# A change to a kernel

A Trainium2 kernel in raw Bass. Each change is traced through the code before it is run; then its result is given, and at the end why.

## The inputs

From the reference program:

~~~python
kernel_name = 'mk_recurrent_d1_jaxref_r4_062429'
_drawn_inputs = setup_inputs
def setup_inputs(seed: int=0):
    np.random.seed(seed)
    _w = jnp.asarray
    def _L0_attn_setup():
        import jax, jax.numpy as jnp
        import numpy as np
        DIM = 256
        NUM_HEADS = 16
        DIM_HEAD = DIM // NUM_HEADS
        NORM = DIM_HEAD ** (-0.5)
        key = jax.random.key(seed)
        k0, k1, k2, k3 = jax.random.split(key, 4)
        B, N = (2, 512)
        x = jax.random.normal(k0, (B, N, DIM), dtype=jnp.float32)
        Wq = jax.random.normal(k1, (NUM_HEADS, DIM_HEAD, DIM_HEAD), dtype=jnp.float32) * DIM_HEAD ** (-0.5)
        Wp = jax.random.normal(k2, (DIM, DIM), dtype=jnp.float32) * DIM ** (-0.5)
        bp = jax.random.normal(k3, (DIM,), dtype=jnp.float32) * 0.01
        return {'x': x, 'Wq': Wq, 'Wp': Wp, 'bp': bp}
    _L0_attn_in = _L0_attn_setup()
    def _L0_ffn_setup():
        import jax, jax.numpy as jnp
        import numpy as np
        import math
        BETA = 0.9
        THRESHOLD = 1.0
        NUM_STEPS = 5
        ALPHA = 2.0
        @jax.custom_vjp
        def spike_fn(u):
            return (u > 0).astype(u.dtype)
        def _spike_fwd(u):
            return (spike_fn(u), u)
        def _spike_bwd(u, g):
            s = jnp.pi / 2.0 * ALPHA * u
            return (g * (ALPHA / 2.0) / (1.0 + s * s),)
        spike_fn.defvjp(_spike_fwd, _spike_bwd)
        key = jax.random.key(seed)
        k1, k2, k3 = jax.random.split(key, 3)
        n_embd = 256
        x = jax.random.normal(k1, (4, 512, n_embd), dtype=jnp.float32)
        W_fc = jax.random.normal(k2, (4 * n_embd, n_embd), dtype=jnp.float32) / math.sqrt(n_embd)
        W_proj = jax.random.normal(k3, (n_embd, 4 * n_embd), dtype=jnp.float32) / math.sqrt(4 * n_embd)
        return {'x': x, 'W_fc': W_fc, 'W_proj': W_proj}
    _L0_ffn_in = _L0_ffn_setup()
    _d = {'L0_attn_x': _L0_attn_in['x'], 'L0_attn_Wq': _L0_attn_in['Wq'], 'L0_attn_Wp': _L0_attn_in['Wp'], 'L0_attn_bp': _L0_attn_in['bp'], 'L0_ffn_W_fc': _L0_ffn_in['W_fc'], 'L0_ffn_W_proj': _L0_ffn_in['W_proj']}
    _x0 = _d['L0_attn_x']
    _d['L0_attn_x'] = jax.random.normal(jax.random.fold_in(jax.random.key(seed), 1), (16, 1024, 256), dtype=_x0.dtype)
    del _x0
    return _d
def setup_inputs(seed=0):
    import zlib
    import numpy as np
    out = dict(_drawn_inputs(seed))
    spreads = {}
    factors = {'L0_attn_bp': 8.0}
    for name, (base, spread) in spreads.items():
        noise = np.random.default_rng([zlib.crc32(name.encode()), seed]).standard_normal(out[name].shape)
        drawn = base * np.exp(spread * noise) if base else spread * noise
        out[name] = jnp.asarray(drawn.astype(out[name].dtype))
    for name, factor in factors.items():
        out[name] = (out[name] * factor).astype(out[name].dtype)
    return out
~~~

## The kernel

This version passes the check below. Parts that the changes do not touch are left out, as marked.

~~~python
from contextlib import ExitStack
from concourse import mybir
FP32 = mybir.dt.float32
FP16 = mybir.dt.float16
BF16 = mybir.dt.bfloat16
INT32 = mybir.dt.int32
ALU = mybir.AluOpType
ACT = mybir.ActivationFunctionType
AX = mybir.AxisListType
B, N, D = 16, 1024, 256
H, DH = 16, 16
F = 4 * D
P = 128
TT = N // P
KD = D // P
KF = F // P
HALF = 512
NH = N // HALF
G = 4
NG = H // G
UNITS = NH * NG
STEPS = UNITS * TT
STRIP = P // G
ROUND = 2
LAG = 4
BLOCKS = {i: 1 for i in range(8)}
SHARE = [1] * 8
LAP = 2
BASES = (0, 64)
ROWS = 64 + 49
LN_EPS = 1e-5
BETA, THRESHOLD, SPIKE_STEPS = 0.9, 1.0, 5
QS = 1024.0
SCORE_SCALE = 4.0 / (QS * QS)
TWO_CROW = 0x6C006C00
CROW = 4096.0
SHIFT = 15.5
R2MAX = 130.0
XS = 1024.0
WS = 4096.0
HS = 64.0
RS = 1024.0
WMAX = 15.0
# ... lines 44 to 47 left out
        mem, spikes = np.float32(0), 0
        for _ in range(SPIKE_STEPS):
# ... lines 50 to 55 left out
        low, high = 0, int(np.float32(64.0).view(np.int32))
# ... lines 57 to 59 left out
        found.append(float(np.int32(high).view(np.float32)))
    return found
FC, Y, PROJ, XT, Q, C = "fc", "y", "proj", "xt", "q", "c"
COUNT = {FC: KF * NH, Y: TT // 2, PROJ: TT // 2, XT: KD * NH, Q: KD * NH, C: NH}
PREP = [(XT, k) for k in range(4)] + [(Q, k) for k in range(4)] + [(C, k) for k in range(2)]
TAIL = [(PROJ, k) for k in range(2, 4)]
BANK = {FC: [k % KF % 3 for k in range(16)], Y: [1, 2, 1, 2], PROJ: [2, 0, 2, 0], XT: [0, 0, 0, 0], Q: [2, 0, 1, 2], C: [1, 2]}
TERMS = ((0, 0), (0, 1), (1, 0))
PIECES = {FC: 6, Y: 48, PROJ: 12}
COLUMNS = {FC: 2, Y: 1, PROJ: 1}
PLAIN = {0: (Q, 0), 1: (Q, 1), 2: (Q, 2), 3: (Q, 3), 5: (C, 0), 6: (C, 1)}
def prep_groups(exact):
    return [group for group in PREP if not (exact and group[0] == C)]
def prep_bank(n):
    return n % 3
def stretches(first, last):
    return (0, 0, 22, 46, 64) if first else (0, 15, 30, 45, 60) if last else (0, 15, 32, 50, 64)
def streams(first, last):
    early = [[(0, FC, k) for k in range(1, 8)] + [(-1, PROJ, 2), (-1, PROJ, 3)],
             [(0, FC, k) for k in range(8)] + [(-1, PROJ, 2)]]
    second = [[(0, Y, 0), (0, FC, 8), (0, Y, 1)], [(-1, PROJ, 3), (0, Y, 1), (0, Y, 0)]]
    if first:
        early = [[], []]
        second = [[(0, Y, 0), (0, Y, 1), (0, FC, 8)], [(0, Y, 1), (0, Y, 0), None]]
    return [(early, [12] * 9), (second, [48, 48, 12] if first else [60, 48]),
            ([[(0, FC, k) for k in range(9, 16)] + [(0, PROJ, 0), (0, PROJ, 1)], [(0, FC, k) for k in range(8, 16)] + [(0, PROJ, 0)]], [12] * 9),
            ([[(0, Y, 2), None if last else (1, FC, 0), (0, Y, 3)], [(0, PROJ, 1), (0, Y, 3), (0, Y, 2)]], [60, 48])]
def slot_starts(begin, end, lengths):
    share = [SHARE[i % TT] for i in range(begin, end)]
    at, slot, starts = 0, begin, []
    for n, length in enumerate(lengths):
        goal = (at + length) / sum(lengths) * sum(share)
        upto = slot + 1
        while upto < end - (len(lengths) - n - 1) and sum(share[:upto - begin]) + SHARE[upto % TT] / 2 <= goal:
            upto += 1
        upto = end if n == len(lengths) - 1 else upto
        own = share[slot - begin:upto - begin]
        starts += [(at + length * sum(own[:i]) / sum(own), slot + i) for i in range(upto - slot)]
        at, slot = at + length, upto
    return starts
def plan(first, last, exact):
    slots, ends = [[] for _ in range(STEPS)], {}
    begins = stretches(first, last)
    for n, (pair, lengths) in enumerate(streams(first, last)):
        if not pair[0]:
            continue
        starts = slot_starts(begins[n], begins[n + 1], lengths)
        pieces = []
# ... lines 108 to 118 left out
        for at, rows, group, i in sorted(pieces):
# ... lines 120 to 128 left out
            if i == PIECES[kind] - 1 and later:
                ends[group] = slot + 0.99
        if last:
            continue
        whole = []
        if n == 1:
            whole = [(XT, k, (12 if first else 18) + k) for k in range(4)]
        if n == 2:
            at = [index for start, index in starts for half in range(9) if abs(start - 12 * half) < 1e-6]
            whole = [(kind, k, at[half]) for half, (kind, k) in PLAIN.items()]
        for kind, k, slot in whole:
            if not (exact and kind == C):
                slots[slot].append((1, kind, k, None, 0, True, True))
                ends[(1, kind, k)] = slot + 0.98
    if exact:
        for pieces in slots:
# ... lines 145 to 147 left out
        ends[group] = -1.0 + 0.1 * group[2]
    return ahead, slots, ends
def placed(first, last, at):
    usual, own = stretches(False, False), stretches(first, last)
    n = max(n for n in range(4) if usual[n] <= at)
    return own[n] + (at - usual[n]) * (own[n + 1] - own[n]) / (usual[n + 1] - usual[n])
# ... lines 154 to 161 left out
        self.pv_done = sem(f"{way}_pv_done")
        self.exp_done = sem(f"{way}_exp_done")
# ... lines 164 to 179 left out
        self.acct_set = sem(f"{way}_acct_set")
# ... lines 181 to 192 left out
        self.vones_set = sem(f"{way}_vones_set")
# ... lines 194 to 201 left out
def build(nc, x, wq_t, wq_e, wp_s, bp, wfc_t, wfc_rows, wproj_t, consts, q_scratch, c_scratch, q_own_scratch,
# ... lines 203 to 207 left out
    with ctx:
        def sb(name, shape, dtype):
            return ctx.enter_context(nc.sbuf_tensor(name, shape, dtype))
        def sem(name):
            return ctx.enter_context(nc.semaphore(name))
# ... lines 213 to 237 left out
        v_ones = sb("v_ones", [P, TT, H, STRIP], FP32)
        NE = 4 * ROUND
# ... lines 240 to 248 left out
        def halves(tensor):
            flat = tensor[:, :, :].rearrange("p a b -> p (a b)").bitcast(FP16)
            return flat.rearrange("p (s a b) -> p s a b", s=2, a=tensor.shape[1])
# ... lines 252 to 267 left out
        scores = [ctx.enter_context(nc.psum_tensor(f"scores{i}", [P, 2, HALF], FP32)) for i in range(2)]
        acc = ctx.enter_context(nc.psum_tensor("acc", [P, HALF], FP32))
        aux = [ctx.enter_context(nc.psum_tensor(f"aux{i}", [P, HALF], FP32)) for i in range(3)]
# ... lines 271 to 287 left out
        def wait(eng, semaphore, value):
            if not (isinstance(value, int) and value <= 0):
                eng.wait_ge(semaphore, value)
        def wait_apart(eng, semaphore, value):
            wait(eng, semaphore, value)
            eng.nop(nofuse=True)
# ... lines 294 to 297 left out
        def batches(eng, body):
            body(0, 0, True, False)
            with nc.Fori(1, B - LAP, LAP, engines=(eng.engine,), hint_back_edge=True) as b:
                for n in range(LAP):
                    body(b + n, (1 + n) % 2, False, False)
            body(B - 1, (B - 1) % 2, False, True)
# ... lines 304 to 366 left out
                def load_again(b, half):
                    wait(sp, s.out_done, b * 32 + 16 * half)
                    sp.dma_start(x_out[:, :, :], x_v[b, :, 4 * half:4 * half + 4, :]).then_inc(s.x_again, 16)
# ... lines 370 to 398 left out
                def body(b, parity, first, last):
                    if exact:
                        place_max(b)
                    elif last:
                        load_checks()
                    if not last:
                        load_x(b + 1)
                    if not first:
                        store_out(b - 1, 1)
                    load_again(b, 0)
                    if last:
                        if not exact:
                            collect_bound()
                        store_out(b, 0)
                        load_again(b, 1)
                        return
                    store_q(b + 1)
                    for g in range(NG - 1):
                        load_stack(b + 1, g)
                    store_out(b, 0)
                    load_again(b, 1)
                    load_stack(b + 1, NG - 1)
# ... lines 421 to 426 left out
        def _(pe):
            def run(s, exact):
# ... lines 429 to 454 left out
                def half_ready(b, kind, k):
                    return s.half_done[kind], b * COUNT[kind] + (k + 1 - (KF if kind == FC else 0))
                def whole_group(b, parity, kind, k, bank):
                    half = k // KF if kind == FC else k // 2
                    cols = slice(half * HALF, (half + 1) * HALF)
                    if kind == FC:
                        f = k % KF
                        for part in range(KD):
                            if exact:
                                ins = nc.tensor.matmul(bank[:, :], w_fc[:, part, f * P:(f + 1) * P], xn_t[parity][:, part, cols],
                                                       start=part == 0, stop=part == KD - 1)
                            else:
                                ins = product(bank[:, :], lambda x: w_fc16[:, x, part, f * P:(f + 1) * P],
                                              lambda x: xn_t16[parity][:, x, part, cols], part == 0, part == KD - 1)
                    elif kind == Y:
                        for t in range(2):
                            col = (2 * k + t) % 4 * P
                            for f in range(KF):
                                if t == 0:
                                    pe.wait_ge(s.h_set, b * 16 + (8 * half + f + 1))
                                ins = nc.tensor.matmul(bank[:, t * D:(t + 1) * D], h_t[:, f, col:col + P], w_proj[:, f, :],
                                                       start=f == 0, stop=f == KF - 1)
                    elif kind == PROJ:
                        pe.wait_ge(s.res_set, b * 8 + (4 * half + 4))
                        for t in range(2):
                            col = (2 * k + t) % 4 * P
                            for pair in range(2):
                                if exact:
                                    ins = nc.tensor.matmul(bank[:, t * D:(t + 1) * D], res[:, half, pair, col:col + P], w_p[:, pair, :],
                                                           start=pair == 0, stop=pair == 1)
                                else:
                                    ins = product(bank[:, t * D:(t + 1) * D], lambda x: res16[:, x, half, pair, col:col + P],
                                                  lambda x: w_p16[:, x, pair, :], pair == 0, pair == 1)
                    elif kind == XT:
                        chunk = k % 2
                        pe.wait_ge(s.xn_set, b * 8 + (4 * half + 4))
                        for t in range(4):
                            ins = nc.tensor.transpose(bank[:, t * P:(t + 1) * P],
                                                      x_tok[:, 4 * half + t, chunk * P:(chunk + 1) * P], ident)
                    elif kind == Q:
                        chunk = k % 2
                        pe.wait_ge(s.xnt_set, b * 4 + (k + 1))
                        if exact:
                            ins = nc.tensor.matmul(bank[:, :], w_q[:, chunk, :], xn_t[parity][:, chunk, cols], start=True, stop=True)
                        else:
                            ins = product(bank[:, :], lambda x: w_q16[:, x, chunk, :], lambda x: xn_t16[parity][:, x, chunk, cols])
                    else:
                        pe.wait_ge(s.sq_set, b * 4 + (2 * k + 2))
                        for chunk in range(KD):
                            ins = nc.tensor.matmul(bank[0:H, :], head_sum[:, chunk, :], q_sq[:, chunk, k * HALF:(k + 1) * HALF],
                                                   start=chunk == 0, stop=chunk == KD - 1)
                    ins.then_inc(s.pe_done[kind], 1)
                def pv(b, i):
                    unit, j = i // TT, i % TT
                    half, g = unit // NG, unit % NG
                    if j == 0:
                        wait(pe, s.acct_set, b * 8 + unit)
                        if half == 0:
                            pe.wait_ge(s.vones_set, b * 4 + (g + 1))
                    pe.wait_ge(s.exp_done, b * 128 + (2 * i + 2))
                    for n in range(G):
                        tile = (2 * i + n // 2) % NE
                        ins = nc.tensor.matmul(acc[STRIP * n:STRIP * (n + 1), :], v_ones[:, j, G * g + n, :],
                                               e[:, tile, n % 2, :], start=j == 0, stop=j == TT - 1)
                    ins.then_inc(s.pv_done, 1)
                def row_maxima(b):
                    for g in range(NG):
                        pe.wait_ge(s.stack_in[g], b * 64 + 64)
                    for i in range(H * TT):
                        head, t = i // TT, i % TT
                        base = BASES[head % 2]
                        if i >= 2:
                            pe.wait_ge(s.max_set, b * 129 + (i - 1))
                        for half in range(NH):
                            ins = nc.tensor.matmul(scores[i % 2][:, half, :],
                                                   q_rows[t // 4][base:base + DH, head // 2, t % 4 * P:(t % 4 + 1) * P],
                                                   q_rows[half][base:base + DH, head // 2, :], start=True, stop=True)
                        ins.then_inc(s.max_scored, 1)
                    pe.wait_ge(s.max_set, b * 129 + 128)
                    nc.tensor.transpose(scores[0][:, 0, 0:P], row_max[:, :, :].rearrange("p h t -> p (h t)"), ident) \
                        .then_inc(s.max_t, 1)
                    pe.wait_ge(s.max_in, b * 64 + 64)
                def score(bank, head, half, j):
# ... lines 538 to 543 left out
                    return nc.tensor.matmul(bank, pick_max[base:base + 33, :], q_rows[half][base:base + 33, at, :], start=False, stop=True)
                def score_tile(b, tile):
                    unit, j = tile // (2 * TT), tile // 2 % TT
                    half, g = unit // NG, unit % NG
                    if tile % (2 * TT) == 0 and half == 0 and not exact:
                        pe.wait_ge(s.stack_in[g], b * 224 + 224)
                    wait(pe, s.exp_done, b * 128 + (tile - 1))
                    for n in range(2):
                        ins = score(scores[tile % 2][:, n, :], G * g + 2 * (tile % 2) + n, half, j)
                    ins.then_inc(s.scored, 1)
# ... lines 554 to 575 left out
                def body(b, parity, first, last):
# ... lines 577 to 586 left out
                    def bank_free(group):
# ... lines 588 to 592 left out
                        return aux[bank]
                    def side(piece):
                        offset, kind, k, rows, i, begins, ends = piece
                        if begins and i == 0:
                            if first and not exact and (kind, k) == (Y, 0):
                                pe.wait_ge(proj_split, 2)
                            if first and not exact and (kind, k) == (PROJ, 0):
                                pe.wait_ge(wp_split, 2)
                            bank_free(piece[:3])
                        bank = aux[BANK[kind][k]]
                        if rows is None:
                            whole_group(b + offset, (parity + offset) % 2, kind, k, bank)
                            return
                        if ends and i == 0:
                            pe.wait_ge(*half_ready(b + offset, kind, k))
                        ins = half_piece(b + offset, (parity + offset) % 2, kind, k, rows, i, begins, ends, bank)
                        if ends and i == PIECES[kind] - 1:
                            ins.then_inc(s.pe_done[kind], 1)
                        if begins and i == PIECES[kind] - 1:
                            ins.then_inc(s.half_done[kind], 1)
                    if first and not exact:
                        pe.wait_ge(fc_split, 2)
                    for group in ahead:
                        bank = bank_free(group)
                        whole_group(b, parity, group[1], group[2], bank)
                    if first and not exact:
                        pe.wait_ge(wp_split, 3)
                    for i in range(STEPS):
                        for n in range(i - LAG, i - LAG + BLOCKS.get(i % TT, 0)):
                            if n >= 0:
                                pv(b, n)
                            elif not first:
                                pv(b - 1, STEPS + n)
                        if i % TT in BLOCKS:
                            score_tile(b, 2 * i)
                            if BLOCKS[i % TT] == 2:
                                score_tile(b, 2 * i + 1)
                        for piece in slots[i]:
                            side(piece)
                        if BLOCKS.get(i % TT) == 2:
                            score_tile(b, 2 * i + 2)
                        else:
                            score_tile(b, 2 * i + 1)
                batches(pe, body)
                for i in range(STEPS - LAG, STEPS):
                    pv(B - 1, i)
                for (kind, k), free in zip(TAIL, ((s.y_set, B * 4), (s.s_set, (B - 1) * 4 + 2))):
                    pe.wait_ge(*free)
                    whole_group(B - 1, (B - 1) % 2, kind, k, aux[BANK[kind][k]])
            run(bounded, False)
            in_general(pe, run)
        @block.scalar
        def _(act):
            def run(s, exact):
                def x_hi(k, bank):
                    chunk, half = k % 2, k // 2
                    act.wait_ge(s.pe_done[XT], k + 1)
                    nc.scalar.activation(xn_t16[0][:, 0, chunk, half * HALF:(half + 1) * HALF], bank[:, :], ACT.Copy,
                                         scale=XS).then_inc(s.xhi_set, 1)
                def tanh(b, k):
                    act.wait_ge(s.cnt_link, b * 20 + (k + 1) * 5)
                    nc.scalar.activation(y_sb[:, k % 2, :], cnt[:, k, :], ACT.Tanh, scale=0.5 / SPIKE_STEPS).then_inc(s.th_set, 1)
                if not exact:
                    act.wait_ge(wq_in, H * 16)
                    nc.scalar.activation(w_q16[:, 0, :, :], w_q[:, :, :], ACT.Copy, scale=WS).then_inc(wq_split, 1)
                if not exact:
                    for k in range(4):
                        x_hi(k, aux[prep_bank(k)])
                if not exact:
                    act.wait_ge(fc_staged, 16)
                    nc.scalar.activation(w_fc16[:, 0, :, :], fc_stage, ACT.Copy, scale=WS).then_inc(fc_split, 1)
                else:
                    act.wait_ge(folded, 2)
                    nc.scalar.activation(w_p[:, :, :], fold_bank, ACT.Copy).then_inc(fold_again, 1)
                def relu_ahead(k):
                    act.wait_ge(s.pe_done[FC], k + 1)
                    wait(act, s.h_set, k - 1)
                    nc.scalar.activation(r[:, k % 2, :], aux[BANK[FC][k]][:, :], ACT.Relu, scale=HS ** 0.5 / (XS * WS)).then_inc(s.relu_set, 1)
                if not exact:
                    act.wait_ge(folded, 1)
                    nc.scalar.activation(w_p16[:, 0, :, :], fold_bank, ACT.Copy, scale=WS).then_inc(wp_split, 1)
                    for k in range(KF):
                        relu_ahead(k)
                        if k == 1:
                            act.wait_ge(proj_staged, 16)
                            nc.scalar.activation(w_proj16[:, 0, :, :], proj_stage, ACT.Copy, scale=WS).then_inc(proj_split, 1)
                def body(b, parity, first, last):
                    tasks = [(0, 42), (1, 50)]
                    if not first:
                        tasks = [(-2, 8), (-1, 20)] + tasks
                    after = [(k, int(placed(first, last, at))) for k, at in tasks]
                    for i in range(STEPS):
                        for tile in range(2 * i, 2 * i + 2):
                            act.wait_ge(s.scored, b * 128 + (tile + 1))
                            wait(act, s.pv_done, b * 64 + (i - NE // 2 + 1))
                            nc.scalar.activation(e[:, tile % NE, :, :], scores[tile % 2][:, :, :], ACT.Exp,
                                                 scale=4.0 if exact else SCORE_SCALE).then_inc(s.exp_done, 1)
                        for k, at in after:
                            if at == i:
                                tanh(b - (k < 0), k % 4)
                batches(act, body)
                for k in range(2, 4):
                    tanh(B - 1, k)
            run(bounded, False)
            in_general(act, run)
        @block.vector
        def _(dve):
# ... lines 700 to 707 left out
            def run(s, exact):
                def ln_stats(b, t):
                    if t == 0:
                        dve.wait_ge(s.x_in, b * 16 + 16)
                        wait(dve, s.xn_set, b * 8)
                    nc.vector.bn_stats(stats[:, t, :], x_tok[:, t, :]).then_inc(s.stat_set, 1)
                    if t == TT - 1:
                        wait_apart(dve, s.rstd_set, b)
                        wait_apart(dve, s.stat_set, b * 8 + 8)
                        for u in range(TT):
                            nc.vector.bn_aggr(mean_var[:, u, :], stats[:, u, :]).then_inc(s.aggr_set, 1)
                def ln_apply(b, t):
                    dve.wait_ge(s.rstd_set, b + 1)
                    nc.vector.tensor_scalar(x_tok[:, t, :], x_tok[:, t, :], mean_var[:, t, 0:1], rstd[:, t:t + 1],
# ... lines 722 to 777 left out
                def relu(b, k, bank, ahead):
                    if not ahead:
                        dve.wait_ge(s.pe_done[FC], b * 16 + (k + 1))
                        wait(dve, s.h_set, b * 16 + (k - 1))
                        nc.vector.tensor_scalar(r[:, k % 2, :], bank[:, :], 0.0, 1.0 if exact else HS ** 0.5 / (XS * WS),
                                                ALU.max, ALU.mult).then_inc(s.relu_set, 1)
                    if exact:
                        return
                    wait(dve, s.pe_done[Y], b * 4 + (2 * (k // KF)))
                    dve.wait_ge(s.relu_set, b * 16 + (k + 1))
                    nc.vector.scalar_tensor_tensor(h_t16[:, 0, k % KF, :], bank[:, :], HS ** 0.5 / (XS * WS), r[:, k % 2, :],
                                                   ALU.mult, ALU.mult).then_inc(s.hhi_set, 1)
                def spikes(b, k, levels):
                    if levels[0] == 0:
                        dve.wait_ge(s.y_set, b * 4 + (k + 1))
                    link = b * 20 + k * 5
                    for n in levels:
# ... lines 795 to 798 left out
                        nc.vector.scalar_tensor_tensor(cnt[:, k, :], y_sb[:, k % 2, :], thresholds[n], cnt[:, k, :],
                                                       ALU.is_ge, ALU.add).then_inc(s.cnt_link, 1)
                def gate(b, k):
                    dve.wait_ge(s.th_set, b * 4 + (k + 1))
                    nc.vector.scalar_tensor_tensor(cnt[:, k, :], y_sb[:, k % 2, :], 1.0, cnt[:, k, :], ALU.add, ALU.mult).then_inc(s.gate_set, 1)
                def take_sums(b, unit):
                    wait(dve, s.scaled_set, b * 8 + unit)
                    if unit % 2 == 0:
                        wait(dve, s.res_set, b * 8 + unit)
                    dve.wait_ge(s.pv_done, b * 64 + (unit + 1) * TT)
                    nc.vector.transpose(acc_t[:, :, :].rearrange("p c r -> p (c r)"), acc[:, :]).then_inc(s.acct_set, 1)
                def normalise(b, unit):
                    own, sums = (slice(DH, STRIP), 0) if unit % 2 else (slice(0, DH), DH)
                    dve.wait_ge(s.acct_set, b * 8 + (unit + 1))
                    nc.vector.reciprocal(recip[:, :, :], acc_t[:, :, sums:sums + 1]).then_inc(s.recip_set, 1)
                    dve.wait_ge(s.recip_set, b * 8 + (unit + 1))
                    nc.vector.tensor_tensor(scaled_t[:, :, own], acc_t[:, :, own],
                                            recip[:, :, :].broadcast_to((P, HALF // STRIP, DH)), ALU.mult).then_inc(s.scaled_set, 1)
                def split_sums(b, pair):
                    wait(dve, s.pe_done[PROJ], (b - 1) * 4 + (2 * (pair // 2) + 2))
                    dve.wait_ge(s.scaled_set, b * 8 + (2 * pair + 2))
                    if exact:
# ... lines 821 to 834 left out
                def add_bias(b, k, bank):
                    dve.wait_ge(s.pe_done[PROJ], b * 4 + (k + 1))
                    wait(dve, s.comb_set, b * 4 + k)
                    for t in range(2):
                        here = slice(t * D, (t + 1) * D)
# ... lines 840 to 854 left out
                def row_maxima(b):
                    wait(dve, s.max_t, b)
                    for i in range(H * TT):
                        dve.wait_ge(s.max_scored, b * 128 + (i + 1))
                        nc.vector.tensor_reduce(row_max[:, i // TT, i % TT:i % TT + 1],
                                                scores[i % 2][:, :, :].rearrange("p a n -> p (a n)"), AX.X, ALU.max) \
                            .then_inc(s.max_set, 1)
                    dve.wait_ge(s.max_t, b + 1)
                    wait(dve, s.max_out, b * 16)
                    nc.vector.tensor_scalar(row_max_t, scores[0][:, 0, 0:P], -1.0, None, ALU.mult).then_inc(s.max_set, 1)
# ... lines 865 to 916 left out
                def body(b, parity, first, last):
# ... lines 918 to 920 left out
                    tasks = []
                    def usual(at):
                        return placed(first, last, at)
                    for (offset, kind, k), at in ends.items():
# ... lines 925 to 935 left out
                        if kind == C:
                            tasks.append((at, c_rows, (b + 1, k, bank)))
                    if not first:
                        for k in range(2, 4):
                            tasks.append((0.001 * k, y_out, (b - 1, k, aux[BANK[Y][k]])))
                        tasks += [(usual(at), task, args) for at, task, args in (
                            (0.9, spikes, (b - 1, 2, (0, 1))), (5.4, spikes, (b - 1, 2, (2, 3, 4))), (10.5, gate, (b - 1, 2)),
                            (16.2, spikes, (b - 1, 3, (0, 1))), (17.7, spikes, (b - 1, 3, (2, 3, 4))), (22.6, gate, (b - 1, 3)),
                            (15.6, combine, (b - 1, 2)), (23.6, combine, (b - 1, 3)))]
                    tasks += [(usual(at), task, args) for at, task, args in (
                        (37.3, spikes, (b, 0, (0, 1))), (39.4, spikes, (b, 0, (2, 3, 4))), (45.3, gate, (b, 0)),
                        (41.3, spikes, (b, 1, (0, 1))), (45.6, spikes, (b, 1, (2, 3, 4))), (52.5, gate, (b, 1)),
                        (50.6, combine, (b, 0)), (53.0, combine, (b, 1)))]
                    if last:
                        for k in range(2, 4):
                            tasks.append((60.5 + (k - 2), spikes, (b, k, range(SPIKE_STEPS))))
                    if not last:
                        stats_at, apply_at = (2.3, 7.6) if first else (7.2, 12.6)
                        for t in range(TT):
                            tasks.append((stats_at + 0.5 * t, ln_stats, (b + 1, t)))
                            tasks.append((apply_at + 0.5 * t, ln_apply, (b + 1, t)))
                    elif not exact:
                        tasks.append((usual(28.0), reduce_bounds, ()))
                        tasks.append((usual(39.0), set_flag, ()))
                    if first and not exact:
                        tasks.append((-0.85, split_fold, ()))
                        tasks.append((-0.65, split_lo, (w_proj16, proj_stage, proj_split)))
                    for unit in range(-1, UNITS - 1):
                        of, which = (b, unit) if unit >= 0 else (b - 1, UNITS - 1)
                        at = TT * unit + TT + LAG - 1 + 0.42
                        if unit >= 0 or not first:
                            tasks.append((at, take_sums, (of, which)))
                            tasks.append((at + 0.01, normalise, (of, which)))
                            if which % 2:
                                wait_for = 2.9 if unit == 1 else 0.6
                                tasks.append((at + wait_for, split_sums, (of, which // 2)))
                                tasks.append((at + wait_for + 0.01, turn_sums, (of, which // 2)))
                    for _, task, args in sorted(tasks, key=lambda task: task[0]):
                        task(*args)
                batches(dve, body)
                for k in range(2, 4):
# ... lines 977 to 987 left out
        def _(pool):
            nc.gpsimd.memset(v_ones[:, :, :, :], 1.0).then_inc(v_set, 1)
            pool.wait_ge(v_set, 1)
            nc.gpsimd.memset(key_row[1], TWO_CROW).then_inc(v_set, 1)
            pool.wait_ge(v_set, 2)
            def run(s, exact):
                def inv_std(b):
                    wait(pool, s.xn_set, b * 8)
                    wait_apart(pool, s.aggr_set, b * 8 + 8)
                    nc.gpsimd.tensor_scalar(var_eps[:, :], mean_var[:, :, 1], LN_EPS, None, ALU.add).then_inc(s.veps_set, 1)
                    pool.wait_ge(s.veps_set, b + 1)
                    nc.gpsimd.tensor_tensor(rstd[:, :], var_eps[:, :], minus_half[:, :], ALU.pow).then_inc(s.rstd_set, 1)
                def square_q(b, k):
                    chunk, half = k % 2, k // 2
                    cols = slice(half * HALF, (half + 1) * HALF)
                    pool.wait_ge(s.qhi_set, b * 4 + (k + 1))
                    wait(pool, s.pe_done[C], b * 2)
                    nc.gpsimd.tensor_tensor(q_sq[:, chunk, cols], q_hi[:, chunk, cols], q_hi[:, chunk, cols], ALU.mult).then_inc(s.sq_set, 1)
                def place_v(b, g):
                    wait(pool, s.pv_done, (b - 1) * 64 + (NG + g + 1) * TT)
                    wait_apart(pool, s.xn_set, b * 8 + 8)
                    at = 16 * (g % 2)
                    nc.gpsimd.tensor_copy(v_ones[:, :, G * g:G * g + G, at:at + DH],
                                          x_tok[:, :, G * g * DH:(G * g + G) * DH].rearrange("p t (h e) -> p t h e", h=G)).then_inc(s.vones_set, 1)
                def square_h(b, k):
                    f = k % KF
                    pool.wait_ge(s.relu_set, b * 16 + (k + 1))
                    wait(pool, s.pe_done[Y], b * 4 + (2 * (k // KF)))
                    tile = r[:, k % 2, :]
                    if exact:
                        nc.gpsimd.tensor_tensor(h_t[:, f, :], tile, tile, ALU.mult).then_inc(s.h_set, 1)
                        return
                    wait(pool, s.h_set, b * 16 + k)
                    nc.gpsimd.tensor_tensor(r_squared[:, :], tile, tile, ALU.mult).then_inc(s.rsq_set, 1)
                    pool.wait_ge(s.hhi_set, b * 16 + (k + 1))
                    pool.wait_ge(s.rsq_set, b * 16 + (k + 1))
                    nc.gpsimd.tensor_tensor(h_t16[:, 1, f, :], r_squared[:, :], h_t16[:, 0, f, :], ALU.subtract).then_inc(s.h_set, 1)
                def square_weights():
                    pool.wait_ge(checks_in, 2 * 16)
                    pool.wait_ge(s.q_out, B * 64)
                    pool.wait_ge(s.sq_set, B * 4)
                    for squares, w in ((fc_rows[:, :, :], fc_rows[:, :, :]), (proj_again[:, :, :], proj_again[:, :, :]),
                                       (wq_squares, w_q[:, :, :].rearrange("p k f -> p (k f)"))):
                        nc.gpsimd.tensor_tensor(squares, w, w, ALU.mult).then_inc(squared, 1)
                pool.wait_ge(w_set, 3)
                inv_std(0)
                if not exact:
# ... lines 1035 to 1038 left out
                def body(b, parity, first, last):
                    _, _, ends = plan(first, last, exact)
                    tasks = []
                    for (offset, kind, k), at in ends.items():
                        if kind == FC:
                            tasks.append((at, square_h, (b, k)))
                        if kind == Q and not exact:
                            tasks.append((at, square_q, (b + 1, k)))
                    if not last:
                        tasks.append((6.2 if first else 11.2, inv_std, (b + 1,)))
                        tasks += [(TT * (NG + g + 1) + LAG - 1 + 0.42, place_v, (b + 1, g)) for g in range(NG)]
                    elif not exact:
                        tasks.append((placed(first, last, 18.0), square_weights, ()))
                    for _, task, args in sorted(tasks, key=lambda task: task[0]):
                        task(*args)
                batches(pool, body)
            run(bounded, False)
            in_general(pool, run)
def kernel(L0_attn_x, L0_attn_Wq, L0_attn_Wp, L0_attn_bp, L0_ffn_W_fc, L0_ffn_W_proj):
# ... lines 1058 to 1077 left out
    args = {k: nc.dram_tensor(k, v.shape, FP32, kind="ExternalInput").ap() for k, v in arrays.items()}
    q_scratch = nc.dram_tensor("q_scratch", (H, 2, DH, N), FP16, kind="Internal").ap()
    c_scratch = nc.dram_tensor("c_scratch", (H, N), FP16, kind="Internal").ap()
    q_own_scratch = nc.dram_tensor("q_own_scratch", (H, DH, N), FP32, kind="Internal").ap()
    max_scratch = nc.dram_tensor("max_scratch", (P, P), FP32, kind="Internal").ap()
    bound_scratch = nc.dram_tensor("bound_scratch", (P, 1), FP32, kind="Internal").ap()
    out = nc.dram_tensor("out", (B, N, D), FP32, kind="ExternalOutput").ap()
# ... lines 1085 to 1089 left out
~~~

## The check

Each version is built for the chip and then run in the instruction-level simulator with its race detector on. The run must end, and the outputs must be finite and agree with the reference within bounds. A version can fail by a data race, a semaphore race, a deadlock, NaN or inf, wrong values, a read of memory that it has not written, or a refusal by the build. The simulator fills memory that was never written with NaN and refuses most reads of bytes that still belong to an earlier tile.

## Change 1, to the kernel above

~~~diff
--- before.py
+++ after.py
@@ -22,9 +22,9 @@
 STEPS = UNITS * TT
 STRIP = P // G
 ROUND = 2
-LAG = 4
-BLOCKS = {i: 1 for i in range(8)}
-SHARE = [1] * 8
+LAG = 7
+BLOCKS = {0: 3, 3: 4, 7: 3, 10: 3, 13: 3}
+TURNS = [(2 * TT * unit + at, length) for unit in range(UNITS) for at, length in BLOCKS.items()]
 LAP = 2
 BASES = (0, 64)
 ROWS = 64 + 49
@@ -63,17 +63,17 @@
 COUNT = {FC: KF * NH, Y: TT // 2, PROJ: TT // 2, XT: KD * NH, Q: KD * NH, C: NH}
 PREP = [(XT, k) for k in range(4)] + [(Q, k) for k in range(4)] + [(C, k) for k in range(2)]
 TAIL = [(PROJ, k) for k in range(2, 4)]
-BANK = {FC: [k % KF % 3 for k in range(16)], Y: [1, 2, 1, 2], PROJ: [2, 0, 2, 0], XT: [0, 0, 0, 0], Q: [2, 0, 1, 2], C: [1, 2]}
+BANK = {FC: [k % KF % 3 for k in range(16)], Y: [1, 2, 1, 2], PROJ: [2, 0, 2, 0], XT: [0, 0, 2, 0], Q: [1, 2, 0, 1], C: [2, 0]}
 TERMS = ((0, 0), (0, 1), (1, 0))
 PIECES = {FC: 6, Y: 48, PROJ: 12}
 COLUMNS = {FC: 2, Y: 1, PROJ: 1}
-PLAIN = {0: (Q, 0), 1: (Q, 1), 2: (Q, 2), 3: (Q, 3), 5: (C, 0), 6: (C, 1)}
+PLAIN = [(XT, 2), (XT, 3), (Q, 0), (Q, 1), (Q, 2), (Q, 3), (C, 0), (C, 1)]
 def prep_groups(exact):
     return [group for group in PREP if not (exact and group[0] == C)]
 def prep_bank(n):
     return n % 3
 def stretches(first, last):
-    return (0, 0, 22, 46, 64) if first else (0, 15, 30, 45, 60) if last else (0, 15, 32, 50, 64)
+    return (0, 0, 12, 29, 40) if first else (0, 9, 18, 27, 36) if last else (0, 9, 20, 30, 40)
 def streams(first, last):
     early = [[(0, FC, k) for k in range(1, 8)] + [(-1, PROJ, 2), (-1, PROJ, 3)],
              [(0, FC, k) for k in range(8)] + [(-1, PROJ, 2)]]
@@ -85,20 +85,14 @@
             ([[(0, FC, k) for k in range(9, 16)] + [(0, PROJ, 0), (0, PROJ, 1)], [(0, FC, k) for k in range(8, 16)] + [(0, PROJ, 0)]], [12] * 9),
             ([[(0, Y, 2), None if last else (1, FC, 0), (0, Y, 3)], [(0, PROJ, 1), (0, Y, 3), (0, Y, 2)]], [60, 48])]
 def slot_starts(begin, end, lengths):
-    share = [SHARE[i % TT] for i in range(begin, end)]
     at, slot, starts = 0, begin, []
     for n, length in enumerate(lengths):
-        goal = (at + length) / sum(lengths) * sum(share)
-        upto = slot + 1
-        while upto < end - (len(lengths) - n - 1) and sum(share[:upto - begin]) + SHARE[upto % TT] / 2 <= goal:
-            upto += 1
-        upto = end if n == len(lengths) - 1 else upto
-        own = share[slot - begin:upto - begin]
-        starts += [(at + length * sum(own[:i]) / sum(own), slot + i) for i in range(upto - slot)]
+        upto = max(slot + 1, begin + round((at + length) / sum(lengths) * (end - begin)))
+        starts += [(at + length * i / (upto - slot), slot + i) for i in range(upto - slot)]
         at, slot = at + length, upto
     return starts
 def plan(first, last, exact):
-    slots, ends = [[] for _ in range(STEPS)], {}
+    slots, ends = [[] for _ in TURNS], {}
     begins = stretches(first, last)
     for n, (pair, lengths) in enumerate(streams(first, last)):
         if not pair[0]:
@@ -132,10 +126,10 @@
             continue
         whole = []
         if n == 1:
-            whole = [(XT, k, (12 if first else 18) + k) for k in range(4)]
+            whole = [(XT, k, (8 if first else 11) + k) for k in range(2)]
         if n == 2:
             at = [index for start, index in starts for half in range(9) if abs(start - 12 * half) < 1e-6]
-            whole = [(kind, k, at[half]) for half, (kind, k) in PLAIN.items()]
+            whole = [(kind, k, at[half]) for half, (kind, k) in enumerate(PLAIN)]
         for kind, k, slot in whole:
             if not (exact and kind == C):
                 slots[slot].append((1, kind, k, None, 0, True, True))
@@ -504,19 +498,24 @@
                             ins = nc.tensor.matmul(bank[0:H, :], head_sum[:, chunk, :], q_sq[:, chunk, k * HALF:(k + 1) * HALF],
                                                    start=chunk == 0, stop=chunk == KD - 1)
                     ins.then_inc(s.pe_done[kind], 1)
-                def pv(b, i):
-                    unit, j = i // TT, i % TT
-                    half, g = unit // NG, unit % NG
-                    if j == 0:
-                        wait(pe, s.acct_set, b * 8 + unit)
-                        if half == 0:
-                            pe.wait_ge(s.vones_set, b * 4 + (g + 1))
-                    pe.wait_ge(s.exp_done, b * 128 + (2 * i + 2))
-                    for n in range(G):
-                        tile = (2 * i + n // 2) % NE
-                        ins = nc.tensor.matmul(acc[STRIP * n:STRIP * (n + 1), :], v_ones[:, j, G * g + n, :],
-                                               e[:, tile, n % 2, :], start=j == 0, stop=j == TT - 1)
-                    ins.then_inc(s.pv_done, 1)
+                def sums(b, at, upto):
+                    while at < upto:
+                        step, low = at // 2, at % 2
+                        high = 2 if at // 2 == (at + 1) // 2 and at + 1 < upto else low + 1
+                        unit, j = step // TT, step % TT
+                        half, g = unit // NG, unit % NG
+                        if j == 0 and low == 0:
+                            wait(pe, s.acct_set, b * 8 + unit)
+                            if half == 0:
+                                pe.wait_ge(s.vones_set, b * 4 + (g + 1))
+                        pe.wait_ge(s.exp_done, b * 128 + (2 * step + 2))
+                        cols = slice(low * HALF // 2, high * HALF // 2)
+                        for n in range(G):
+                            tile = (2 * step + n // 2) % NE
+                            ins = nc.tensor.matmul(acc[STRIP * n:STRIP * (n + 1), cols], v_ones[:, j, G * g + n, :], e[:, tile, n % 2, cols],
+                                                   start=j == 0 and low == 0, stop=j == TT - 1 and high == 2)
+                        ins.then_inc(s.pv_done, high - low)
+                        at += high - low
                 def row_maxima(b):
                     for g in range(NG):
                         pe.wait_ge(s.stack_in[g], b * 64 + 64)
@@ -617,25 +616,23 @@
                         whole_group(b, parity, group[1], group[2], bank)
                     if first and not exact:
                         pe.wait_ge(wp_split, 3)
-                    for i in range(STEPS):
-                        for n in range(i - LAG, i - LAG + BLOCKS.get(i % TT, 0)):
-                            if n >= 0:
-                                pv(b, n)
-                            elif not first:
-                                pv(b - 1, STEPS + n)
-                        if i % TT in BLOCKS:
-                            score_tile(b, 2 * i)
-                            if BLOCKS[i % TT] == 2:
-                                score_tile(b, 2 * i + 1)
-                        for piece in slots[i]:
+                    for (at, length), pieces in zip(TURNS, slots):
+                        if at >= LAG:
+                            sums(b, at - LAG, at - LAG + length)
+                        elif not first:
+                            sums(b - 1, 2 * STEPS + at - LAG, 2 * STEPS + at - LAG + length)
+                        score_tile(b, at)
+                        score_tile(b, at + 1)
+                        early = len(pieces) if length == 3 else len(pieces) * 3 // 5
+                        for piece in pieces[:early]:
                             side(piece)
-                        if BLOCKS.get(i % TT) == 2:
-                            score_tile(b, 2 * i + 2)
-                        else:
-                            score_tile(b, 2 * i + 1)
+                        score_tile(b, at + 2)
+                        for piece in pieces[early:]:
+                            side(piece)
+                        if length == 4:
+                            score_tile(b, at + 3)
                 batches(pe, body)
-                for i in range(STEPS - LAG, STEPS):
-                    pv(B - 1, i)
+                sums(B - 1, 2 * STEPS - LAG, 2 * STEPS)
                 for (kind, k), free in zip(TAIL, ((s.y_set, B * 4), (s.s_set, (B - 1) * 4 + 2))):
                     pe.wait_ge(*free)
                     whole_group(B - 1, (B - 1) % 2, kind, k, aux[BANK[kind][k]])
@@ -677,18 +674,18 @@
                             act.wait_ge(proj_staged, 16)
                             nc.scalar.activation(w_proj16[:, 0, :, :], proj_stage, ACT.Copy, scale=WS).then_inc(proj_split, 1)
                 def body(b, parity, first, last):
-                    tasks = [(0, 42), (1, 50)]
+                    tasks = [(0, 27), (1, 33)]
                     if not first:
-                        tasks = [(-2, 8), (-1, 20)] + tasks
-                    after = [(k, int(placed(first, last, at))) for k, at in tasks]
-                    for i in range(STEPS):
-                        for tile in range(2 * i, 2 * i + 2):
+                        tasks = [(-2, 4), (-1, 17)] + tasks
+                    after = [(k, int(placed(first, last, turn))) for k, turn in tasks]
+                    for turn, (at, length) in enumerate(TURNS):
+                        for tile in range(at, at + length):
                             act.wait_ge(s.scored, b * 128 + (tile + 1))
-                            wait(act, s.pv_done, b * 64 + (i - NE // 2 + 1))
+                            wait(act, s.pv_done, b * 128 + (2 * ((tile - NE) // 2) + 2))
                             nc.scalar.activation(e[:, tile % NE, :, :], scores[tile % 2][:, :, :], ACT.Exp,
                                                  scale=4.0 if exact else SCORE_SCALE).then_inc(s.exp_done, 1)
-                        for k, at in after:
-                            if at == i:
+                        for k, when in after:
+                            if when == turn:
                                 tanh(b - (k < 0), k % 4)
                 batches(act, body)
                 for k in range(2, 4):
@@ -805,7 +802,7 @@
                     wait(dve, s.scaled_set, b * 8 + unit)
                     if unit % 2 == 0:
                         wait(dve, s.res_set, b * 8 + unit)
-                    dve.wait_ge(s.pv_done, b * 64 + (unit + 1) * TT)
+                    dve.wait_ge(s.pv_done, b * 128 + (unit + 1) * 2 * TT)
                     nc.vector.transpose(acc_t[:, :, :].rearrange("p c r -> p (c r)"), acc[:, :]).then_inc(s.acct_set, 1)
                 def normalise(b, unit):
                     own, sums = (slice(DH, STRIP), 0) if unit % 2 else (slice(0, DH), DH)
@@ -939,35 +936,35 @@
                         for k in range(2, 4):
                             tasks.append((0.001 * k, y_out, (b - 1, k, aux[BANK[Y][k]])))
                         tasks += [(usual(at), task, args) for at, task, args in (
-                            (0.9, spikes, (b - 1, 2, (0, 1))), (5.4, spikes, (b - 1, 2, (2, 3, 4))), (10.5, gate, (b - 1, 2)),
-                            (16.2, spikes, (b - 1, 3, (0, 1))), (17.7, spikes, (b - 1, 3, (2, 3, 4))), (22.6, gate, (b - 1, 3)),
-                            (15.6, combine, (b - 1, 2)), (23.6, combine, (b - 1, 3)))]
+                            (0.3, spikes, (b - 1, 2, (0, 1))), (3.3, spikes, (b - 1, 2, (2, 3, 4))), (5.6, gate, (b - 1, 2)),
+                            (14.6, spikes, (b - 1, 3, (0, 1))), (15.6, spikes, (b - 1, 3, (2, 3, 4))), (18.6, gate, (b - 1, 3)),
+                            (9.6, combine, (b - 1, 2)), (19.2, combine, (b - 1, 3)))]
                     tasks += [(usual(at), task, args) for at, task, args in (
-                        (37.3, spikes, (b, 0, (0, 1))), (39.4, spikes, (b, 0, (2, 3, 4))), (45.3, gate, (b, 0)),
-                        (41.3, spikes, (b, 1, (0, 1))), (45.6, spikes, (b, 1, (2, 3, 4))), (52.5, gate, (b, 1)),
-                        (50.6, combine, (b, 0)), (53.0, combine, (b, 1)))]
+                        (25.3, spikes, (b, 0, (0, 1))), (26.6, spikes, (b, 0, (2, 3, 4))), (28.6, gate, (b, 0)),
+                        (31.9, spikes, (b, 1, (0, 1))), (32.6, spikes, (b, 1, (2, 3, 4))), (34.6, gate, (b, 1)),
+                        (30.4, combine, (b, 0)), (35.2, combine, (b, 1)))]
                     if last:
                         for k in range(2, 4):
-                            tasks.append((60.5 + (k - 2), spikes, (b, k, range(SPIKE_STEPS))))
+                            tasks.append((36.6 + (k - 2), spikes, (b, k, range(SPIKE_STEPS))))
                     if not last:
-                        stats_at, apply_at = (2.3, 7.6) if first else (7.2, 12.6)
+                        (stats_at, stats_by), (apply_at, apply_by) = ((2.0, 0.4), (5.4, 0.35)) if first else ((4.4, 0.55), (9.3, 0.5))
                         for t in range(TT):
-                            tasks.append((stats_at + 0.5 * t, ln_stats, (b + 1, t)))
-                            tasks.append((apply_at + 0.5 * t, ln_apply, (b + 1, t)))
+                            tasks.append((stats_at + stats_by * t, ln_stats, (b + 1, t)))
+                            tasks.append((apply_at + apply_by * t, ln_apply, (b + 1, t)))
                     elif not exact:
-                        tasks.append((usual(28.0), reduce_bounds, ()))
-                        tasks.append((usual(39.0), set_flag, ()))
+                        tasks.append((usual(17.0), reduce_bounds, ()))
+                        tasks.append((usual(24.0), set_flag, ()))
                     if first and not exact:
                         tasks.append((-0.85, split_fold, ()))
                         tasks.append((-0.65, split_lo, (w_proj16, proj_stage, proj_split)))
                     for unit in range(-1, UNITS - 1):
                         of, which = (b, unit) if unit >= 0 else (b - 1, UNITS - 1)
-                        at = TT * unit + TT + LAG - 1 + 0.42
+                        at = len(BLOCKS) * (unit + 1) + 1.4
                         if unit >= 0 or not first:
                             tasks.append((at, take_sums, (of, which)))
                             tasks.append((at + 0.01, normalise, (of, which)))
                             if which % 2:
-                                wait_for = 2.9 if unit == 1 else 0.6
+                                wait_for = {-1: 1.1, 1: 0.8, 3: 3.0, 5: 0.6}[unit]
                                 tasks.append((at + wait_for, split_sums, (of, which // 2)))
                                 tasks.append((at + wait_for + 0.01, turn_sums, (of, which // 2)))
                     for _, task, args in sorted(tasks, key=lambda task: task[0]):
@@ -1004,7 +1001,7 @@
                     wait(pool, s.pe_done[C], b * 2)
                     nc.gpsimd.tensor_tensor(q_sq[:, chunk, cols], q_hi[:, chunk, cols], q_hi[:, chunk, cols], ALU.mult).then_inc(s.sq_set, 1)
                 def place_v(b, g):
-                    wait(pool, s.pv_done, (b - 1) * 64 + (NG + g + 1) * TT)
+                    wait(pool, s.pv_done, (b - 1) * 128 + (NG + g + 1) * 2 * TT)
                     wait_apart(pool, s.xn_set, b * 8 + 8)
                     at = 16 * (g % 2)
                     nc.gpsimd.tensor_copy(v_ones[:, :, G * g:G * g + G, at:at + DH],
@@ -1045,10 +1042,10 @@
                         if kind == Q and not exact:
                             tasks.append((at, square_q, (b + 1, k)))
                     if not last:
-                        tasks.append((6.2 if first else 11.2, inv_std, (b + 1,)))
-                        tasks += [(TT * (NG + g + 1) + LAG - 1 + 0.42, place_v, (b + 1, g)) for g in range(NG)]
+                        tasks.append((5.0 if first else 8.6, inv_std, (b + 1,)))
+                        tasks += [(len(BLOCKS) * (NG + g + 1) + 1.4, place_v, (b + 1, g)) for g in range(NG)]
                     elif not exact:
-                        tasks.append((placed(first, last, 18.0), square_weights, ()))
+                        tasks.append((placed(first, last, 11.0), square_weights, ()))
                     for _, task, args in sorted(tasks, key=lambda task: task[0]):
                         task(*args)
                 batches(pool, body)
~~~

### Trace

1. The diff, in order.
   - Constants: `LAG` becomes 7 half-steps. `BLOCKS` becomes turns of 3, 4, 3, 3 and 3 score tiles, and `TURNS` is new.
   - `BANK` changes for XT, Q and C, and `PLAIN` becomes a list that now holds XT 2 and 3. `stretches`, `slot_starts` and `plan` are recounted in turns.
   - PE: `pv` becomes `sums`, which may do half of the columns of `acc` and raises `pv_done` by 1 or 2. The turn loop is rewritten.
   - ACT: the exp loop and the tanh turns. DVE, Pool: task times, and waits on `pv_done` scaled from 64 to 128 per batch.

2. Turn arithmetic. The lengths sum to 3+4+3+3+3 = 16 = 2*TT, so 8 units give 40 turns and 128 tiles. `at` within a unit is 0, 3, 7, 10, 13. `stretches` ends at 40, or 36 for the last batch, which leaves turns 36 to 39 with no pieces. `zip(TURNS, slots)` pairs 40 with 40.

3. Does `sums` cover each half exactly once? At `at` = 0 (not first) it runs halves 121..123 of b-1; at `at` = 3, 124..127; at `at` = 7, 0..2 of b. The last turn, `at` = 125, runs 118..120. The tail `sums(B-1, 121, 128)` does the rest. In 0..2: index 0 gives low 0, high 2 and +2; index 2 gives step 1, low 0, high 1 and +1. The next turn starts at 3: step 1, low 1, high 2. Every half is done once, and a unit raises the count by 16.

4. PSUM flags. Could `start=j == 0 and low == 0` wipe or miss a half? A start on columns 0:256 would clear the bits of the whole bank in that quadrant, per the Trainium skill's PSUM page, and the second half would then find clear bits and overwrite. In practice unit u begins at turn 5u+2 with index 16u and does both halves at once, with start over all 512 columns. Strips of 32 partitions are separate quadrants. Later split pieces accumulate on set bits. Values are sound.

5. `acc` handover. Unit u-1 ends in turn 5u+1 (`at` = 16u+3, halves 16u-4..16u-1). `take_sums` waits `b * 128 + (unit + 1) * 2 * TT`, a count reached only by the final half. The next unit's first matmul waits `acct_set` at b*8+u. The increment sits on the last of four matmuls, and the TensorE page says matmuls complete in program order. This handover is ordered both ways.

6. The `e` ring. NE = 8. `exp` of tile t waits for 2*((t-8)//2)+2 halves, the whole step that reads slot t%8. Tile 8 needs 2 and tile 9 needs 2; tile 10 needs 4. Turn `at` = 7 leaves pv_done at 3 and covers tiles 7..9. Turn `at` = 10 leaves 6, and its tiles 10..12 need at most 6. Turn `at` = 3 of a later batch leaves b*128, and tile 6 needs (6-8)//2 = -1, that is b*128. The last turn leaves 121, while tile 127 needs 120. No exp waits for a later turn, and none overwrites unread data.

7. PE waits on exp. `sums` needs tiles up to 2*step+1. For `at` = 3, length 4 in b-1, that is tile 127, already scored. For `at` = 19 the largest half is 15, step 7, tile 15, scored in the turn before. `score_tile(at + 1)` needs exps only through `at`-1. No cycle between PE and ACT.

8. Bank rotation in stretch 2. At half h, FC 9+h begins and FC 8+h ends, so one bank is spare: h=0 uses 0,1 and XT2 takes 2; h=1 uses 1,2 and XT3 takes 0; h=2 uses 2,0 and Q0 takes 1; h=3 spare 2, Q1; h=4 spare 0, Q2; h=5 spare 1, Q3; h=6 spare 2, C0; h=7 (FC15 in 1, PROJ0 in 2) spare 0, C1. The new tables match all eight. XT0 and XT1 use bank 0 at slots 11 and 12, after PROJ3 (slots 9 to 10) and before FC8 (about slot 13 or 14). In the first batch they use slots 8 and 9 with FC8 at 11. The body of `bank_free` is left out, so its exact waits are not judged.

9. `slot_starts`. Nine lengths over 10 slots round to ends 1, 2, 3, 4, 6, 7, 8, 9, 10, so `at[half]` exists for all eight entries. First batch: 17 slots. Stretch 1 first gives ends 5, 11, 12. No list index runs out.

10. LayerNorm chain. Usual: stats 4.4 to 8.25, Pool `inv_std` 8.6, apply 9.3 to 12.8; t=3 is at 10.8, before XT0 at 11. First: stats to 4.8, `inv_std` 5.0, apply 5.4 to 7.85, XT at 8. XT2 comes at slot 20 or later.

11. Spike chain, is any tanh placed before its spikes? Usual: spikes 3.3, tanh turn 4, gate 5.6; 15.6, 17, 18.6; 26.6, 27, 28.6; 32.6, 33, 34.6. First through `placed`: tanh 0 at 23, spikes 23.22; tanh runs after the exps of its turn, and DVE work before 23.22 needs only earlier slots and sums up to turn 21. Last: tanh 1 at 29, spikes 29.34, the same shape. `combine` of (b,0) at 30.4 follows the end of PROJ0 in slot 29; in the last batch 27.36 follows 26.99. These delays cannot close a cycle.

12. Attention output. `split_sums` for units 1, 3, 5, 7 run at 12.2, 24.4, 32 and 2.5 of the next body. PROJ0 starts at slot 28 usually and at 25 in the first and last bodies, after 24.4. PROJ2 starts at slot 7, after 2.5. `take_sums` of even units (6.4, 16.4, 26.4, 36.4) follows each `res_set`.

13. Pool. `place_v` of g=3 falls last in the body, at 41.4, and waits for a whole batch of sums, completed by turn 1 of the next body before that turn's pieces. Turn 0 of PE begins FC1 in bank 1, which needs no new Pool square of that body. C1's squares (Q3 at half 5) come before slot 28, with `place_v` at 26.4 between, itself fed by turn 26.

14. Increment of 2: `then_inc(s.pv_done, high - low)`. The Trainium skill lists compute increments of 1, without saying that the builder refuses 2. All increments come from PE and all waits are thresholds, so no ambiguity follows. Unseen waits on `pv_done` with the old scale cannot be ruled out, though every printed one is rescaled.

15. Weighing: the riskiest new access is the exp overwriting `e[:, tile % NE, ...]`, closed by `wait(act, s.pv_done, b * 128 + (2 * ((tile - NE) // 2) + 2))`. The bank rotation, checked half by half, also closes. Remaining doubt lies in the left-out `bank_free` and the increment of 2. The forecast is that the version passes.

Verdict before the run: it passes the check (chance of passing: 77 in 100).

### Result

The version passed the check. It also gave the right result on a Trainium2 chip.

## Why change 1 passed

A near version deadlocked:

~~~text
DeadlockException: Deadlock detected!
simulate(): machine quiescent with 8 timeline(s) still parked — deadlock:
  Core 0: PE waits for DVE, DVE waits for PE.
  The program has branches, so an instruction said to be still to come may never run.
  Core 0: PE is stuck at I-3228 (EventSemaphore, just before kernel.py:486): bounded_hhi_set (Sem141) is 24 and must be >= 25. DVE I-20586 (TensorScalarPtr, kernel.py:785) adds 1 on each pass of its loop, and DVE is stuck in that loop at I-20804; 47 more instructions would add to it.
[cut]
~~~

From that version to this one:

~~~diff
--- before.py
+++ after.py
@@ -127,5 +127,5 @@
         whole = []
         if n == 1:
-            whole = [(XT, k, (8 if first else 12) + k) for k in range(2)]
+            whole = [(XT, k, (8 if first else 11) + k) for k in range(2)]
         if n == 2:
             at = [index for start, index in starts for half in range(9) if abs(start - 12 * half) < 1e-6]
~~~

The place that could most easily break is aux bank 0 in the second stretch. `XT: [0, 0, 2, 0]` puts XT 0 and 1 there, between PROJ 3 and FC 8.

In an ordinary batch the stretch covers slots 9 to 19. `[60, 48]` gives slots 9 to 14 the first 60 units, 10 units a slot. PROJ 3 fills units 0 to 12, slots 9 and 10. FC 8 starts at unit 48, so by this count its first piece falls in slot 13 (the placement lines are left out). `(8 if first else 11) + k` puts XT 0 and 1 in slots 11 and 12, between the two.

The near version used 12, so XT 1 sat in slot 13. Whole groups are appended after the pieces, so FC 8 already held bank 0. The message fits: `kernel.py:486`, counted from the hunk headers, is the XT transpose, and `hhi_set` 25 is 16 + 9, FC 8 of batch 1. The add it lacks follows `dve.wait_ge(s.pe_done[FC], b * 16 + (k + 1))`, which needs the second half of FC 8, issued after XT 1 on the same PE queue. The wait itself is probably in the left-out `bank_free`. Batch 0 is safe: XT at 8 and 9, FC 8 at 11.

The rule comes from the code and the message: a bank's next user must not be queued between the two halves of the group holding it.

The trace in hindsight. The forecast was right. Step 8 decided it: XT 0 and 1 "after PROJ3 (slots 9 to 10) and before FC8". It left "about slot 13 or 14"; the first piece counts to slot 13, so the margin is a single slot, which the trace did not note. It rested partly on the left-out `bank_free`.

Step 10 is false for one batch: "XT2 comes at slot 20 or later"; in the first batch it comes at slot 12. The conclusion holds, since `ln_apply` ends there at 7.85. Step 7 slips too: tile 15 is not "scored in the turn before" `at` = 19, which is `at` = 16 with tiles 16 to 18, but two turns before, at `at` = 13. Its conclusion holds, since that is earlier still.

The pass settles step 14's doubts in practice: the increment of 2 builds, and no left-out `pv_done` wait broke the run.

To carry over. When a schedule is recounted in new slots, check for each group placed whole that no half-issued group holds its bank at that slot, because its wait then needs matmuls queued behind it on the same engine. Do this for the first, ordinary and last batches separately.
